# A change to a kernel

A Trainium2 kernel in raw Bass. Each change is traced through the code before it is run; then its result is given, and at the end why.

## The inputs

From the reference program:

~~~python
kernel_name = 'mk_conv_preact_d1_conv_nhwc768_9e1717'
_drawn_inputs = setup_inputs
def setup_inputs(seed: int = 0):
    np.random.seed(seed)
    _w = jnp.asarray
    def _rec_inputs():
        import jax
        import jax.numpy as jnp
        _gk = jax.random.key(seed)
        x = -0.0001538 + 1 * jax.random.normal(jax.random.fold_in(_gk, 1), (8, 32, 32, 768), jnp.float32)
        return x
    x = _rec_inputs()
    def _L0_conv_setup():
        import jax, jax.numpy as jnp
        import numpy as np
        B, Hs, Ws, DIM = (8, 32, 32, 768)
        NH, HD = (12, 64)
        def get_rel_pos(size, rel_pos):
            coords = jnp.arange(size)[:, None] - jnp.arange(size)[None, :] + (size - 1)
            return rel_pos[coords]
        key = jax.random.key(seed)
        ks = jax.random.split(key, 7)
        inv = 1.0 / np.sqrt(DIM)
        return {'x': jax.random.normal(ks[0], (B, Hs, Ws, DIM), jnp.float32), 'qkv_w': jax.random.normal(ks[1], (3 * DIM, DIM), jnp.float32) * inv, 'qkv_b': jax.random.normal(ks[2], (3 * DIM,), jnp.float32) * 0.02, 'proj_w': jax.random.normal(ks[3], (DIM, DIM), jnp.float32) * inv, 'proj_b': jax.random.normal(ks[4], (DIM,), jnp.float32) * 0.02, 'rel_pos_h': jax.random.normal(ks[5], (2 * Hs - 1, HD), jnp.float32) * 0.02, 'rel_pos_w': jax.random.normal(ks[6], (2 * Ws - 1, HD), jnp.float32) * 0.02}
    _L0_conv_all = _L0_conv_setup()
    _L0_conv_in = {k: v for k, v in _L0_conv_all.items() if k in ('qkv_w', 'qkv_b', 'proj_w', 'proj_b', 'rel_pos_h', 'rel_pos_w', )}
    del _L0_conv_all
    return {
        "x": x,
        "L0_conv_qkv_w": _L0_conv_in["qkv_w"],
        "L0_conv_qkv_b": _L0_conv_in["qkv_b"],
        "L0_conv_proj_w": _L0_conv_in["proj_w"],
        "L0_conv_proj_b": _L0_conv_in["proj_b"],
        "L0_conv_rel_pos_h": _L0_conv_in["rel_pos_h"],
        "L0_conv_rel_pos_w": _L0_conv_in["rel_pos_w"],
    }
def setup_inputs(seed=0):
    import zlib
    import numpy as np
    out = dict(_drawn_inputs(seed))
    spreads = {}
    factors = {'L0_conv_qkv_b': 2.739,
     'L0_conv_proj_b': 2.841,
     'L0_conv_rel_pos_h': 3.294,
     'L0_conv_rel_pos_w': 2.838}
    for name, (base, spread) in spreads.items():
        noise = np.random.default_rng([zlib.crc32(name.encode()), seed]).standard_normal(out[name].shape)
        drawn = base * np.exp(spread * noise) if base else spread * noise
        out[name] = jnp.asarray(drawn.astype(out[name].dtype))
    for name, factor in factors.items():
        out[name] = (out[name] * factor).astype(out[name].dtype)
    return out
~~~

## The kernel

This version passes the check below. Parts that the changes do not touch are left out, as marked.

~~~python
from contextlib import ExitStack
import numpy as np
import concourse.bass as bass
from concourse import mybir
F32 = mybir.dt.float32
F32R = mybir.dt.float32r
ACT = mybir.ActivationFunctionType
ALU = mybir.AluOpType
AX_X = mybir.AxisListType.X
P = 128
B, HS, WS, C = 8, 32, 32, 768
T = HS * WS
HALF = T // 2
NH, D = 12, 64
NPAIR = NH // 2
NIT = B * NPAIR
CB = C // P
KB = T // P
NREL = 2 * HS - 1
GROUP = C // 32
PER_GROUP = GROUP // CB
EPS = 1e-5
SCALE = float(D) ** -0.5
def positive(value):
    return not isinstance(value, int) or value > 0
def words(ap):
    return ap.bitcast(F32)
def project_qkv(nc, x_t, w_t, bias_cols, group_mean, qk_hi, qk_lo, v_rows):
    QK = 2 * CB
    VN = C // 2
    VG = 2 * (HALF // P)
    NG = QK + VG
    BANKS, SLOTS = 5, 4
    with ExitStack() as ctx:
        sb = lambda name, shape, dt: ctx.enter_context(nc.sbuf_tensor(name, shape, dt))
        sem = lambda name: ctx.enter_context(nc.semaphore(name))
# ... lines 37 to 40 left out
        x_raw = sb("x_raw", [P, CB, T], F32)
        out_slots = sb("out_slots", [P, SLOTS * (2 * HALF + VN)], F32)
        out_hi, out_lo = (out_slots[:, i * SLOTS * HALF:(i + 1) * SLOTS * HALF].rearrange("p (s t) -> p s t", s=SLOTS) for i in range(2))
        out_v = out_slots[:, 2 * SLOTS * HALF:].rearrange("p (s t) -> p s t", s=SLOTS)
        q_stages = [out_slots[:, at:at + 2 * C].rearrange("p (k n) -> p k n", k=2)
                    for at in (0, 2 * C, SLOTS * (2 * HALF + VN) - 2 * C)]
        kv_stages = [q_stages[2][:, i, :] for i in range(2)]
        bias = sb("bias", [P, QK], F32)
# ... lines 49 to 57 left out
        ps = ctx.enter_context(nc.psum_tensor("ps_qkv", [P, BANKS, HALF], F32))
        ps_stat = ctx.enter_context(nc.psum_tensor("ps_stat", [P, HALF], F32))
# ... lines 60 to 72 left out
        v_out = sem("v_out")
        qk_stored = [sem(f"qk_stored{i}") for i in range(SLOTS)]
        v_stored = [sem(f"v_stored{i}") for i in range(SLOTS)]
        block = ctx.enter_context(nc.Block())
        def q_part(tensor, c):
            return tensor[:, 2 * c:2 * c + 2, 0:C]
        def kv_part(tensor, c):
            n = 1 + c // CB
            return tensor[:, c % CB, n * C:(n + 1) * C]
        kv_scale = lambda c: SCALE if c < CB else 1.0
        @block.sync
        def _(sp):
            sp.dma_start(bias[:, :], bias_cols).then_inc(consts_in, 16)
            sp.dma_start(averager[:, :], group_mean).then_inc(consts_in, 16)
            x0 = x_t[0].rearrange("(p k) t -> p k t", k=CB)
            for c in range(2):
                ks = slice(c * CB // 2, (c + 1) * CB // 2)
                sp.dma_start(x_raw[:, ks, :], x0[:, ks, :]).then_inc(x0_in[c], 16)
            w_rows = w_t.rearrange("(p k) n -> p k n", k=CB)
            def load_kv(c):
                if c >= 2:
                    sp.wait_ge(kv_lo_done, c - 1)
                sp.dma_start(kv_stages[c % 2], kv_part(w_rows, c)).then_inc(wkv_in[c % 2], 16)
            for c in range(3):
                sp.dma_start(q_stages[c], q_part(w_rows, c)).then_inc(wq_in[c], 16)
            sp.wait_ge(q_lo_done, 3)
            load_kv(0)
            load_kv(1)
            def image(i, last):
                for h in range(2):
                    n = 2 * i + h
                    for g in range(QK):
                        sp.wait_ge(lo_out, n * QK + g + 1)
                        rows = slice((g % CB) * P, (g % CB + 1) * P)
                        cols = slice(h * HALF, (h + 1) * HALF)
                        s = g % SLOTS
                        sp.dma_start(qk_hi[g // CB][i, rows, cols], out_hi[:, s, :]).then_inc(qk_stored[s], 16)
                        sp.dma_start(qk_lo[g // CB][i, rows, cols], out_lo[:, s, :]).then_inc(qk_stored[s], 16)
                        first = isinstance(n, int) and n == 0
                        if first and g + 2 < 2 * CB:
                            load_kv(g + 2)
                        if h == 0 and g == (9 if first else 1) and not last:
                            sp.wait_ge(x_lo_done, 2 * i + 2)
                            sp.dma_start(x_raw[:, :, :], x_t[i + 1].rearrange("(p k) t -> p k t", k=CB)).then_inc(x_in, 16)
                    for g in range(VG):
                        sp.wait_ge(v_out, VG + n * VG + g + 1)
                        kb, c = h * (HALF // P) + g // 2, g % 2
                        dst = v_rows[i, c * (NPAIR // 2):(c + 1) * (NPAIR // 2), :, kb, :].rearrange("j p d -> p j d")
                        sp.dma_start(dst, out_v[:, g % SLOTS, :].rearrange("p (j d) -> p j d", d=P)).then_inc(v_stored[g % SLOTS], 16)
            image(0, False)
            with sp.Fori(1, B - 1) as i:
                image(i, False)
            image(B - 1, True)
            for s in range(SLOTS):
                sp.wait_ge(qk_stored[s], 32 * 2 * B * QK // SLOTS)
                sp.wait_ge(v_stored[s], 16 * 2 * B * VG // SLOTS)
        @block.scalar
        def _(act):
            act.sem_inc(v_out, VG)
            def split_kv_hi(c):
                act.wait_ge(wkv_in[c % 2], 16 * (c // 2 + 1))
                nc.scalar.activation(kv_part(w_hi, c), kv_stages[c % 2], ACT.Identity, scale=kv_scale(c)).then_inc(w_hi_done, 1)
            def deviation(i):
                act.wait_ge(var_ready, i + 1)
                nc.scalar.activation(std[:, :], gvar[:, :], ACT.Sqrt).then_inc(std_ready, 1)
            def split_hi(n, h):
                act.wait_ge(x_normed, n + 1)
                nc.scalar.activation(x_hi[:, h], x_raw[:, :, h * HALF:(h + 1) * HALF], ACT.Identity).then_inc(x_hi_done, 1)
            def image(i, last):
                split_hi(2 * i + 1, 1)
                for h in range(2):
                    n = 2 * i + h
                    if h == 1 and not last:
                        split_hi(2 * i + 2, 0)
                    for g in range(QK):
                        if isinstance(n, int) and n == 0:
                            split_kv_hi(g)
                        s = g % SLOTS
                        if positive(32 * (n * (QK // SLOTS) + g // SLOTS)):
                            act.wait_ge(qk_stored[s], 32 * (n * (QK // SLOTS) + g // SLOTS))
                        act.wait_ge(group_done, n * NG + g + 1)
                        nc.scalar.activation(out_hi[:, s, :].bitcast(F32R), ps[:, g % BANKS, :], ACT.Identity,
                                             bias=bias[:, g:g + 1]).then_inc(hi_out, 1)
                    for g in range(VG):
                        if g == (7 if isinstance(n, int) and n == 0 else 5) and h == 0 and not last:
                            deviation(i + 1)
                        if positive(16 * (n * (VG // SLOTS) + g // SLOTS)):
                            act.wait_ge(v_stored[g % SLOTS], 16 * (n * (VG // SLOTS) + g // SLOTS))
                        act.wait_ge(group_done, n * NG + QK + g + 1)
                        nc.scalar.activation(out_v[:, g % SLOTS, :], ps[:, (QK + g) % BANKS, 0:VN],
                                             ACT.Identity).then_inc(v_out, 1)
            for c in range(3):
                if c == 2:
                    deviation(0)
                act.wait_ge(wq_in[c], 16)
                nc.scalar.activation(q_part(w_hi, c), q_stages[c], ACT.Identity).then_inc(w_hi_done, 1)
            split_hi(0, 0)
            image(0, False)
            with act.Fori(1, B - 1) as i:
                image(i, False)
            image(B - 1, True)
        @block.gpsimd
        def _(pool):
            for c in range(3):
                pool.wait_ge(w_hi_done, c + 1)
                nc.gpsimd.tensor_tensor(q_part(w_lo, c), q_stages[c], words(q_part(w_hi, c)), ALU.subtract).then_inc(q_lo_done, 1)
        @block.vector
        def _(dve):
            dve.wait_ge(consts_in, 32)
            nc.vector.tensor_scalar(bias[:, CB:QK], bias[:, CB:QK], SCALE, None, ALU.mult).then_inc(dve_step, 1)
            def split_kv_lo(c):
                dve.wait_ge(w_hi_done, 3 + c + 1)
                nc.vector.scalar_tensor_tensor(kv_part(w_lo, c), kv_stages[c % 2], kv_scale(c), words(kv_part(w_hi, c)),
                                               ALU.mult, ALU.subtract).then_inc(kv_lo_done, 1)
            STEPS = 2 * CB + 6
            def statistics(i):
                base = 1 + i * STEPS
                first = isinstance(i, int) and i == 0
                if not first:
                    dve.wait_ge(x_in, 16 * i)
                for j in range(2 * CB):
                    if first and j % CB == 0:
                        dve.wait_ge(x0_in[j // CB], 16)
                    nc.vector.bn_stats(stats[:, j, :], x_raw[:, j // 2, (j % 2) * HALF:(j % 2 + 1) * HALF]).then_inc(dve_step, 1)
                dve.wait_ge(dve_step, base + 2 * CB)
                nc.vector.memset(spread[:, :], 0.0)
                nc.vector.bn_aggr(moments[:, :], stats[:, :, :].rearrange("p a b -> p (a b)")).then_inc(part_mean, 1)
            def group_variance(i):
                base = 1 + i * STEPS + 2 * CB
                dve.wait_ge(gmean_ps, i + 1)
                nc.vector.tensor_copy(gmean[:, :], ps_stat[:, 0:2]).then_inc(dve_step, 1)
                dve.wait_ge(dve_step, base + 1)
                nc.vector.tensor_tensor(shift[:, :], moments[:, :], gmean[:, :], ALU.subtract).then_inc(dve_step, 1)
                dve.wait_ge(dve_step, base + 2)
                nc.vector.tensor_tensor(spread[:, :], shift[:, :], shift[:, :], ALU.mult).then_inc(dve_step, 1)
                dve.wait_ge(dve_step, base + 3)
                nc.vector.tensor_tensor(spread[:, 1:2], spread[:, 0:1], moments[:, 1:2], ALU.add).then_inc(part_var, 1)
            def reciprocal_deviation(i):
                base = 1 + i * STEPS + 2 * CB + 3
                dve.wait_ge(gvar_ps, i + 1)
                nc.vector.tensor_scalar(gvar[:, :], ps_stat[:, 0:2], EPS, None, ALU.add).then_inc(var_ready, 1)
                dve.wait_ge(std_ready, i + 1)
                nc.vector.reciprocal(rstd[:, :], std[:, :]).then_inc(dve_step, 3)
            def normalise(n, h, i):
                dve.wait_ge(dve_step, 1 + (i + 1) * STEPS)
                if positive((n - 1) * NG):
                    dve.wait_ge(group_done, (n - 1) * NG)
                xh = x_raw[:, :, h * HALF:(h + 1) * HALF]
                nc.vector.tensor_scalar(xh, xh, gmean[:, 0:1], rstd[:, 1:2], ALU.subtract, ALU.mult).then_inc(x_normed, 1)
                dve.wait_ge(x_hi_done, n + 1)
                nc.vector.tensor_tensor(x_lo[:, h], xh, words(x_hi[:, h]), ALU.subtract).then_inc(x_lo_done, 1)
            def image(i, last):
                normalise(2 * i + 1, 1, i)
                for h in range(2):
# ... lines 227 to 229 left out
                    for g in range(QK):
                        s = g % SLOTS
                        first = isinstance(n, int) and n == 0
                        if first:
# ... lines 234 to 239 left out
                        nc.vector.scalar_tensor_tensor(out_lo[:, s, :].bitcast(F32R), ps[:, g % BANKS, :], bias[:, g:g + 1],
                                                       out_hi[:, s, :], ALU.add, ALU.subtract).then_inc(lo_out, 1)
                    if isinstance(n, int) and n == 0:
                        statistics(1)
# ... lines 244 to 255 left out
        def _(pe):
            def group_average(done, ready, col, i):
                pe.wait_ge(ready, i + 1)
                nc.tensor.matmul(ps_stat[:, 0:2], averager[:, :], col, start=True, stop=True).then_inc(done, 1)
            def image(i, last):
                for h in range(2):
                    n = 2 * i + h
                    pe.wait_ge(x_lo_done, n + 1)
                    for g in range(NG):
                        if isinstance(n, int) and n == 0 and g in (QK // 2, QK):
                            pe.wait_ge(kv_lo_done, CB if g < QK else 2 * CB)
                        if BANKS <= g < BANKS + QK:
                            pe.wait_ge(lo_out, n * QK + g - BANKS + 1)
                        else:
                            before = g - BANKS - QK if g >= BANKS else g - BANKS
                            pe.wait_ge(v_out, VG + n * VG + before + 1)
                        if g < QK:
                            out = ps[:, g % BANKS, :]
                            cols = slice(g * P, (g + 1) * P)
                            for k in range(CB):
                                a = [(w_hi, x_hi), (w_hi, x_lo), (w_lo, x_hi)]
                                for j, (w, x) in enumerate(a):
                                    last_mm = nc.tensor.matmul(out, w[:, k, cols], x[:, h, k, :],
                                                               start=(k == 0 and j == 0), stop=(k == CB - 1 and j == 2))
                        else:
                            t, c = (g - QK) // 2, (g - QK) % 2
                            out = ps[:, g % BANKS, 0:VN]
                            toks = slice(t * P, (t + 1) * P)
                            cols = slice(2 * C + c * VN, 2 * C + (c + 1) * VN)
                            for k in range(CB):
                                a = [(x_hi, w_hi), (x_hi, w_lo), (x_lo, w_hi)]
                                for j, (x, w) in enumerate(a):
                                    last_mm = nc.tensor.matmul(out, x[:, h, k, toks], w[:, k, cols],
                                                               start=(k == 0 and j == 0), stop=(k == CB - 1 and j == 2))
                        last_mm.then_inc(group_done, 1)
                        first = isinstance(n, int) and n == 0
                        if h == 0 and not last and g == (QK + 5 if first else QK - 2):
                            group_average(gmean_ps, part_mean, moments[:, :], i + 1)
                        if h == 0 and not last and g == (QK + 7 if first else QK + 2):
                            group_average(gvar_ps, part_var, spread[:, 0:2], i + 1)
            pe.wait_ge(consts_in, 32)
            group_average(gmean_ps, part_mean, moments[:, :], 0)
            group_average(gvar_ps, part_var, spread[:, 0:2], 0)
            pe.wait_ge(q_lo_done, 3)
            image(0, False)
            with pe.Fori(1, B - 1) as i:
                image(i, False)
            image(B - 1, True)
def attend(nc, qk_hi, qk_lo, v_pairs, rel_tables, one_hots, identity, rel_scratch, den_scratch, rec_scratch, o_pairs,
# ... lines 305 to 307 left out
    SLOTS = 4
    with ExitStack() as ctx:
        sb = lambda name, shape, dt: ctx.enter_context(nc.sbuf_tensor(name, shape, dt))
        pb = lambda name, shape: ctx.enter_context(nc.psum_tensor(name, shape, F32))
        sem = lambda name: ctx.enter_context(nc.semaphore(name))
        two = lambda name, shape, dt: [sb(f"{name}{i}", shape, dt) for i in range(2)]
# ... lines 314 to 323 left out
        rel = sb("rel", [P, T], F32)
        prob = sb("prob", [P, 2, SLOTS, T], F32)
        prob_sum = sb("prob_sum", [P, 2, T], F32)
        raw = sb("raw", [P, T], F32)
        den = sb("den", [P, T], F32)
# ... lines 329 to 358 left out
        wp_part = {n: k for k, n in enumerate((0, 1, 2, NIT - 3, NIT - 2, NIT - 1))}
        s_done, exp_done, pv_done = sem("s_done"), sem("exp_done"), sem("pv_done")
        sums = [sem("sum0"), sem("sum1")]
        den_done, den_out, rec_small, raw_out, o_done = (
            sem(n) for n in ("den_done", "den_out", "rec_small", "raw_out", "o_done"))
        block = ctx.enter_context(nc.Block())
        SCORES = 2 * KB
        TILES = 2 * 2 * KB
        TILE_AT = ((), (), (4, 5, 6, 7)) + 3 * ((0, 2, 3, 5, 6, 7),) + ((0, 2, 4, 6, 7), (0, 2, 4, 5, 6))
        PER_STEP = [len(at) for at in TILE_AT]
        FIRST_TILE = [sum(PER_STEP[:kb]) for kb in range(KB)]
        MEMSETS = 7
        def pairs(engine, pair):
            for n in range(3):
                pair(n, n % 2)
            with engine.Fori(1, NIT // 2 - 2) as j:
                pair(2 * j + 1, 1)
                pair(2 * j + 2, 0)
            for n in range(NIT - 3, NIT):
                pair(n, n % 2)
        def rel_rows(n, s, e, axis):
            if axis == 0:
                return rel[h_rows[e], :], q_hi[s][h_rows[e], e, :], q_lo[s][h_rows[e], e, :]
            high, low = (x[s][w_rows[e], e, :].rearrange("p (h w) -> p h w", w=WS) for x in (q_hi, q_lo))
            return rel[w_rows[e], :].rearrange("p (w h) -> p h w", h=HS), high, low
        def rel_low(engine, n, s, e, axis):
            raw_rows, high, low = rel_rows(n, s, e, axis)
            engine.wait_ge(rel_hi_done[e], 2 * n + axis + 1)
            engine.tensor_tensor(low, raw_rows, words(high), ALU.subtract).then_inc(rel_lo_done[e], 1)
        def before(n, end):
            return not isinstance(n, int) or n < end
        @block.sync
        def _(sp):
            def load_qp(n):
                for part, src in enumerate((q_hi_d, q_lo_d)):
                    sp.dma_start(words(qp[own[part], :, :]), src[n].rearrange("(e p) t -> p e t", e=2)).then_inc(qp_in, 16)
            sp.wait_ge(memsets, 1)
            for a, table in enumerate(rel_tables):
                for e in range(2):
                    sp.dma_start(offs[own[e], 0, a * D:a * D + NREL], table).then_inc(tables_in, 16)
            load_qp(0)
            for e in range(2):
                sp.dma_start(raw[own[e], :], one_hots).then_inc(consts_in, 16)
            sp.dma_start(ident[:, :], identity).then_inc(consts_in, 16)
            def load_high(n, s):
                for e in range(2):
                    for dst, src in ((q_hi, q_hi_d), (k_hi, k_hi_d)):
                        sp.dma_start(words(dst[s][own[e], e, :]), src[n][own[e], :]).then_inc(hi_in, 16)
            def load_low(n, s):
                for dst, src in ((q_lo, q_lo_d), (k_lo, k_lo_d)):
                    for e in range(2):
                        sp.dma_start(words(dst[s][own[e], e, :]), src[n][own[e], :]).then_inc(lo_v_in, 16)
            def load_v(n, s):
                sp.dma_start(v[s][:, :, :], v_pairs[n]).then_inc(lo_v_in, 16)
            def store_offs(n, s):
                for e in range(2):
                    sp.wait_ge(offs_out, 8 * n + 4 * (e + 1))
                    sp.dma_start(rel_scratch[s, e], offs[:, e, :]).then_inc(offs_stored, 16)
            def load_rel(n, s):
                sp.wait_ge(offs_stored, 32 * (n + 1))
                for a, rows in enumerate((h_rows, w_rows)):
                    for e in range(2):
                        src = bass.AP(rel_scratch.tensor, ((2 * s + e) * P + a * D) * T, [[T, HS], [T + WS, HS], [1, WS]])
                        sp.dma_start(rel[rows[e], :].rearrange("p (a b) -> p a b", b=WS), src).then_inc(rel_in, 16)
            def load_max_rows(n, s):
                sp.wait_ge(max_t_done, n + 1)
                for e in range(2):
                    dst = words(q_max[s][max_row[e], e, :]).rearrange("p (a b) -> p a b", b=P)
                    sp.dma_start(dst, words(mx_t[e * KB:(e + 1) * KB, :])).then_inc(max_rows_in, 16)
            def reshape_denominators(n):
                sp.wait_ge(den_out, n + 1)
                sp.dma_start(den_scratch, den[0:P:D, :]).then_inc(den_stored, 16)
                sp.wait_ge(den_stored, 16 * (n + 1))
                sp.dma_start(den_cols[:, :], den_scratch.rearrange("e (p j) -> (e p) j", j=2 * T // P)).then_inc(den_in, 16)
                sp.wait_ge(rec_small, n + 1)
                sp.dma_start(rec_scratch.rearrange("e (p j) -> (e p) j", j=2 * T // P), rec_cols[:, :]).then_inc(rec_stored, 16)
                if positive(n):
                    sp.wait_ge(o_done, n)
                sp.wait_ge(rec_stored, 16 * (n + 1))
                for e in range(2):
                    src = bass.AP(rec_scratch.tensor, e * T, [[0, D], [1, T]])
                    sp.dma_start(rec[own[e], :], src).then_inc(rec_in, 16)
            def store_o(n):
                sp.wait_ge(o_done, n + 1)
                sp.dma_start(o_pairs[n], o[:, :]).then_inc(o_stored, 16)
            sp.wait_ge(memsets, MEMSETS)
            load_high(0, 0)
            store_offs(0, 0)
            load_qp(1)
            load_rel(0, 0)
            load_low(0, 0)
            load_v(0, 0)
            store_offs(1, 1)
            load_qp(2)
            for e in range(2):
                sp.wait_ge(rel_lo_done[e], 2)
            load_rel(1, 1)
            load_max_rows(0, 0)
            def pair(n, s):
                if before(n, NIT - 1):
                    if positive(SCORES * n):
                        sp.wait_ge(s_done, SCORES * n)
                    load_high(n + 1, 1 - s)
                if before(n, NIT - 2):
                    store_offs(n + 2, s)
                if before(n, NIT - 1):
                    load_low(n + 1, 1 - s)
                    if positive(KB * n):
                        sp.wait_ge(pv_done, KB * n)
                    load_v(n + 1, 1 - s)
                if positive(n):
                    reshape_denominators(n - 1)
                if positive(n - 1):
                    store_o(n - 2)
                if before(n, NIT - 2):
                    for e in range(2):
                        sp.wait_ge(rel_lo_done[e], 2 * (n + 2))
                if isinstance(n, int):
                    k = wp_part[n]
                    if k > 0:
                        sp.wait_ge(wp_lo_done, k)
                    sp.dma_start(wp_raw[:, :], proj_w_t[k * P:(k + 1) * P, :]).then_inc(wp_in, 16)
                if before(n, NIT - 3):
                    load_qp(n + 3)
                if before(n, NIT - 2):
                    load_rel(n + 2, s)
                if before(n, NIT - 1):
                    load_max_rows(n + 1, 1 - s)
            pairs(sp, pair)
            store_o(NIT - 2)
            store_o(NIT - 1)
            sp.wait_ge(o_stored, 16 * NIT)
        @block.gpsimd
        def _(pool):
            def low_rows(n, s, axis):
                rel_low(pool, n, s, 1, axis)
                pool.wait_ge(rel_lo_done[1], 2 * n + axis + 1)
            nc.gpsimd.memset(offs[:, 0, 0:P], 0.0).then_inc(memsets, 1)
            nc.gpsimd.memset(ones[:, :], 1.0).then_inc(memsets, 1)
            for s in range(2):
                nc.gpsimd.memset(words(k_lo[s][:, :, :]), 0.0).then_inc(memsets, 1)
                nc.gpsimd.memset(words(q_max[s][:, :, :]), 0.0).then_inc(memsets, 1)
            nc.gpsimd.memset(mx[:, :], 0.0).then_inc(memsets, 1)
            pool.wait_ge(memsets, MEMSETS)
            low_rows(0, 0, 0)
            low_rows(0, 0, 1)
            def pair(n, s):
                for kb in range(1, KB):
                    if kb in (3, 4) and before(n, NIT - 1):
                        pool.wait_ge(sums[0], (KB - 1) * n + kb - 1)
                        low_rows(n + 1, 1 - s, kb - 3)
                    pool.wait_ge(exp_done, SCORES * n + 2 * kb + 1)
                    if kb == 1:
                        if positive(n):
                            pool.wait_ge(den_done, n)
                        nc.gpsimd.tensor_tensor(prob_sum[:, 0, :], prob[:, 0, 0, :], prob[:, 0, 1, :], ALU.add).then_inc(sums[0], 1)
                    else:
                        pool.wait_ge(sums[0], (KB - 1) * n + kb - 1)
                        nc.gpsimd.tensor_tensor(prob_sum[:, 0, :], prob_sum[:, 0, :], prob[:, 0, kb % SLOTS, :],
                                                ALU.add).then_inc(sums[0], 1)
            pairs(pool, pair)
        @block.scalar
        def _(act):
            act.wait_ge(tables_in, 16 * 4)
            nc.scalar.activation(table_hi[:, :], offs[:, 0, 0:P], ACT.Identity).then_inc(table_hi_done, 1)
            act.wait_ge(tables_done, 1)
            def copy_offs(n, chunks=range(4)):
                for c in chunks:
                    e, half = c // 2, c % 2
                    act.wait_ge(offs_done, 4 * n + c + 1)
                    if half == 0 and positive(n):
                        act.wait_ge(offs_stored, 32 * n)
                    cols = slice(half * HALF, (half + 1) * HALF)
                    nc.scalar.activation(offs[own[0], e, cols], aux[own[0], cols], ACT.Identity).then_inc(offs_out, 1)
                    nc.scalar.activation(offs[own[1], e, :].rearrange("p (w h) -> p h w", h=HS)[:, half * HS // 2:(half + 1) * HS // 2, :],
                                         aux[own[1], cols].rearrange("p (h w) -> p h w", w=WS), ACT.Identity).then_inc(offs_out, 1)
            def rel_high(n, s):
                act.wait_ge(rel_in, 64 * (n + 1))
                for axis in range(2):
                    raw_rows, high, _ = rel_rows(n, s, 1, axis)
                    nc.scalar.activation(high, raw_rows, ACT.Identity).then_inc(rel_hi_done[1], 1)
            def copy_q(n, s):
                act.wait_ge(hi_in, 16 * 4 * (n + 1))
                for e in range(2):
                    nc.scalar.activation(q_max[s][own[e], e, :], words(q_hi[s][own[e], e, :]), ACT.Identity).then_inc(q_copied, 1)
            def copy_output(n):
                act.wait_ge(pv_done, KB * (n + 1))
                if positive(n):
                    act.wait_ge(o_done, n)
                nc.scalar.activation(raw[:, :], ps_o[:, :], ACT.Identity).then_inc(raw_out, 1)
            def copy_denominators(n):
                act.wait_ge(den_done, n + 1)
                if positive(n):
                    act.wait_ge(den_stored, 16 * n)
                nc.scalar.activation(den[:, :], aux[:, :], ACT.Identity).then_inc(den_out, 1)
            copy_offs(0)
            act.wait_ge(consts_in, 16 * 3)
            for s in range(2):
                for e in range(2):
                    nc.scalar.activation(k_hi[s][own[1 - e], e, :], raw[own[1 - e], :], ACT.Identity).then_inc(one_hots_out, 1)
            copy_offs(1)
            rel_high(0, 0)
            copy_q(0, 0)
            def exp(n, kb, e):
                act.wait_ge(s_done, SCORES * n + 2 * kb + e + 1)
                if positive(KB * n + kb - SLOTS + 1):
                    act.wait_ge(pv_done, KB * n + kb - SLOTS + 1)
                    summed = max(kb - SLOTS, 1) if kb >= SLOTS else kb - SLOTS + 1
                    act.wait_ge(sums[e], (KB - 1) * n + summed)
                nc.scalar.activation(prob[:, e, kb % SLOTS, :], ps_s[:, e, :], ACT.Exp).then_inc(exp_done, 1)
            def pair(n, s):
                for kb in range(KB):
                    for e in range(2):
                        if kb == 0 and before(n, NIT - 2):
                            copy_offs(n + 2, (e,))
                        exp(n, kb, e)
                    if kb == 0 and positive(n):
                        copy_output(n - 1)
                    if kb == 0 and before(n, NIT - 2):
                        copy_offs(n + 2, (2, 3))
                    if kb == 1 and positive(n):
                        copy_denominators(n - 1)
                    if kb == 2 and before(n, NIT - 1):
                        rel_high(n + 1, 1 - s)
                    if kb == 3 and before(n, NIT - 1):
                        copy_q(n + 1, 1 - s)
                    if kb == 5 and isinstance(n, int):
                        k = wp_part[n]
                        act.wait_ge(wp_in, 16 * (k + 1))
                        nc.scalar.activation(wp_hi[:, k, :], wp_raw[:, :], ACT.Identity).then_inc(wp_hi_done, 1)
            pairs(act, pair)
            copy_output(NIT - 1)
        @block.vector
        def _(dve):
            dve.wait_ge(table_hi_done, 1)
            nc.vector.tensor_tensor(table_lo[:, :], offs[:, 0, 0:P], words(table_hi[:, :]), ALU.subtract).then_inc(tables_done, 1)
            dve.wait_ge(memsets, MEMSETS)
            for s in range(2):
                for e in range(2):
                    nc.vector.memset(words(k_lo[s][max_row[e], e, :]), 1.0).then_inc(ones_rows, 1)
            def split_rel(n, s):
                dve.wait_ge(rel_in, 64 * (n + 1))
                if positive(SCORES * (n - 1)):
                    dve.wait_ge(s_done, SCORES * (n - 1))
                for axis in range(2):
                    raw_rows, high, _ = rel_rows(n, s, 0, axis)
                    nc.vector.tensor_copy(high, raw_rows).then_inc(rel_hi_done[0], 1)
                for axis in range(2):
                    rel_low(dve, n, s, 0, axis)
            def row_max(n, t):
                dve.wait_ge(tile_done, TILES * n + t + 1)
                if t == 0 and positive(n):
                    dve.wait_ge(max_ready, n)
                nc.vector.reduce_max(half_max[:, t:t + 1], aux[:, (t % 2) * HALF:(t % 2 + 1) * HALF], AX_X).then_inc(max_done, 1)
            def negate_max(n):
                dve.wait_ge(max_done, TILES * (n + 1))
                if positive(n):
                    dve.wait_ge(max_t_ps, n)
                nc.vector.reduce_max(mx[:, 0:2 * KB], half_max[:, :].rearrange("p (t h) -> p t h", h=2), AX_X).then_inc(max_ready, 1)
                dve.wait_ge(max_t_ps, n + 1)
                if positive(n):
                    dve.wait_ge(max_rows_in, 32 * n)
                nc.vector.tensor_scalar(mx_t[:, :], aux[0:2 * KB, 0:P], -1.0, None, ALU.mult).then_inc(max_t_done, 1)
            def add(n, kb):
                dve.wait_ge(exp_done, SCORES * n + 2 * kb + 2)
                if kb == 1:
                    if positive(n):
                        dve.wait_ge(den_done, n)
                    nc.vector.tensor_tensor(prob_sum[:, 1, :], prob[:, 1, 0, :], prob[:, 1, 1, :], ALU.add).then_inc(sums[1], 1)
                else:
                    dve.wait_ge(sums[1], (KB - 1) * n + kb - 1)
                    nc.vector.tensor_tensor(prob_sum[:, 1, :], prob_sum[:, 1, :], prob[:, 1, kb % SLOTS, :],
                                            ALU.add).then_inc(sums[1], 1)
            def invert_denominators(n):
                dve.wait_ge(den_in, 16 * (n + 1))
                if positive(n):
                    dve.wait_ge(rec_stored, 16 * n)
                nc.vector.reciprocal(rec_cols[:, :], den_cols[:, :]).then_inc(rec_small, 1)
            def normalise(n):
                dve.wait_ge(rec_in, 32 * (n + 1))
                dve.wait_ge(raw_out, n + 1)
                if positive(n):
                    dve.wait_ge(o_stored, 16 * n)
                nc.vector.tensor_tensor(o[:, :], raw[:, :], rec[:, :], ALU.mult).then_inc(o_done, 1)
            split_rel(0, 0)
            for u in range(2 * KB):
                dve.wait_ge(tile_done, 2 * (u + 1))
                nc.vector.reduce_max(half_max[:, 2 * u:2 * u + 2], ps_s[:, u % 2, :].rearrange("p (h t) -> p h t", h=2),
                                     AX_X).then_inc(max_done, 2)
            negate_max(0)
            def pair(n, s):
                if positive(n):
                    add(n - 1, KB - 2)
                    add(n - 1, KB - 1)
                if positive(n - 1):
                    normalise(n - 2)
                if before(n, NIT - 1):
                    split_rel(n + 1, 1 - s)
                for kb in range(1, KB):
                    tiles = range(FIRST_TILE[kb], FIRST_TILE[kb] + PER_STEP[kb]) if before(n, NIT - 1) else ()
                    for t in tiles[:-1]:
                        row_max(n + 1, t)
                    if 2 <= kb < KB - 1:
                        add(n, kb - 1)
                    for t in tiles[-1:]:
                        row_max(n + 1, t)
                    if kb == 4 and positive(n):
                        invert_denominators(n - 1)
                    if kb == 6 and isinstance(n, int):
                        k = wp_part[n]
                        dve.wait_ge(wp_hi_done, k + 1)
                        nc.vector.tensor_tensor(wp_lo[:, k, :], wp_raw[:, :], words(wp_hi[:, k, :]),
                                                ALU.subtract).then_inc(wp_lo_done, 1)
                if before(n, NIT - 1):
                    negate_max(n + 1)
            pairs(dve, pair)
            add(NIT - 1, KB - 2)
            add(NIT - 1, KB - 1)
            normalise(NIT - 2)
            dve.wait_ge(den_done, NIT)
            dve.wait_ge(o_done, NIT - 1)
            nc.vector.reciprocal(rec[:, :], aux[:, :]).then_inc(last_rec, 1)
            dve.wait_ge(last_rec, 1)
            dve.wait_ge(raw_out, NIT)
            dve.wait_ge(o_stored, 16 * (NIT - 1))
            nc.vector.tensor_tensor(o[:, :], raw[:, :], rec[:, :], ALU.mult).then_inc(o_done, 1)
        @block.tensor
        def _(pe):
            def offsets(n, chunks=range(4)):
                pe.wait_ge(qp_in, 32 * (n + 1))
                for c in chunks:
                    e, half = c // 2, c % 2
                    cols = slice(half * HALF, (half + 1) * HALF)
                    if c < 2:
                        if positive(n - 1):
                            pe.wait_ge(max_t_done, n - 1)
                        elif isinstance(n, int) and n == 1:
                            pe.wait_ge(offs_out, 8)
                    else:
                        pe.wait_ge(offs_out, 8 * n + 2 * (c - 1))
                    nc.tensor.matmul(aux[:, cols], table_hi[:, :], qp[:, e, cols], start=True, stop=False)
                    nc.tensor.matmul(aux[:, cols], table_lo[:, :], qp[:, e, cols], start=False, stop=True).then_inc(offs_done, 1)
            def max_tile(n, s, t):
                e, qb, half = t // (2 * KB), t // 2 % KB, t % 2
                if t == 0:
                    if before(n, NIT - 1):
                        pe.wait_ge(offs_out, 8 * (n + 2))
                    if positive(n - 1):
                        pe.wait_ge(den_out, n - 1)
                    pe.wait_ge(hi_in, 16 * 4 * (n + 1))
                if t >= 2:
                    pe.wait_ge(max_done, TILES * n + t - 1)
                if t % (2 * KB) == 0:
                    pe.wait_ge(rel_hi_done[e], 2 * (n + 1))
                mm = nc.tensor.matmul(aux[:, half * HALF:(half + 1) * HALF], q_hi[s][:, e, qb * P:(qb + 1) * P],
                                      k_hi[s][:, e, half * HALF:(half + 1) * HALF], start=True, stop=True)
                mm.then_inc(tile_done, 1)
            def transpose_max(n):
                pe.wait_ge(max_ready, n + 1)
                nc.tensor.transpose(aux[:, 0:P], mx[:, :], ident[:, :]).then_inc(max_t_ps, 1)
            def scores(n, s, e, kb, j):
                keys = slice(kb * P, (kb + 1) * P)
                if j == 0:
                    if kb == 0 and e == 0:
                        pe.wait_ge(lo_v_in, 16 * 5 * (n + 1))
                        for i in range(2):
                            pe.wait_ge(rel_lo_done[i], 2 * (n + 1))
                        pe.wait_ge(q_copied, 2 * (n + 1))
                    if positive(SCORES * n + 2 * (kb - 1) + e + 1):
                        pe.wait_ge(exp_done, SCORES * n + 2 * (kb - 1) + e + 1)
                if j == 2 and kb == 0 and e == 0:
                    pe.wait_ge(max_rows_in, 32 * (n + 1))
                k, q = ((k_hi, q_hi), (k_hi, q_lo), (k_lo, q_max))[j]
                for half in range(2):
                    cols = slice(half * HALF, (half + 1) * HALF)
                    mm = nc.tensor.matmul(ps_s[:, e, cols], k[s][:, e, keys], q[s][:, e, cols],
                                          start=(j == 0), stop=(j == 2))
                if j == 2:
                    mm.then_inc(s_done, 1)
            def values(n, s, kb):
                pe.wait_ge(exp_done, SCORES * n + 2 * kb + 2)
                for half in range(2):
                    for e in range(2):
                        cols = slice(half * HALF, (half + 1) * HALF)
                        mm = nc.tensor.matmul(ps_o[own[e], cols], v[s][:, kb, own[e]], prob[:, e, kb % SLOTS, cols],
                                              start=(kb == 0), stop=(kb == KB - 1))
                mm.then_inc(pv_done, 1)
            def denominators(n):
                if before(n, NIT - 3):
                    pe.wait_ge(offs_out, 8 * (n + 4))
                if before(n, NIT - 1):
                    pe.wait_ge(max_t_done, n + 2)
                for e in range(2):
                    pe.wait_ge(sums[e], (KB - 1) * (n + 1))
                for half in range(2):
                    for e in range(2):
                        cols = slice(half * HALF, (half + 1) * HALF)
                        mm = nc.tensor.matmul(aux[own[e], cols], ones[:, :], prob_sum[:, e, cols], start=True, stop=True)
                mm.then_inc(den_done, 1)
            pe.wait_ge(tables_done, 1)
            offsets(0)
            offsets(1)
            pe.wait_ge(memsets, MEMSETS)
            pe.wait_ge(one_hots_out, 4)
            pe.wait_ge(ones_rows, 4)
            pe.wait_ge(hi_in, 16 * 4)
            for u in range(2 * KB):
                e, qb = u // KB, u % KB
                if qb == 0:
                    pe.wait_ge(rel_hi_done[e], 2)
                if u >= 2:
                    pe.wait_ge(max_done, 2 * (u - 1))
                for half in range(2):
                    cols = slice(half * HALF, (half + 1) * HALF)
                    mm = nc.tensor.matmul(ps_s[:, u % 2, cols], q_hi[0][:, e, qb * P:(qb + 1) * P], k_hi[0][:, e, cols],
                                          start=True, stop=True)
                mm.then_inc(tile_done, 2)
            transpose_max(0)
            def first_step(n, s):
                more = before(n, NIT - 2)
                for e in range(2):
                    scores(n, s, e, 0, 0)
                    scores(n, s, e, 0, 1)
                if more:
                    offsets(n + 2, (0,))
                if positive(n):
                    values(n - 1, 1 - s, KB - 1)
                scores(n, s, 0, 0, 2)
                if more:
                    offsets(n + 2, (1, 2))
                scores(n, s, 1, 0, 2)
            def step(n, s, kb):
                t = FIRST_TILE[kb]
                def tile(place):
                    nonlocal t
                    if place in TILE_AT[kb] and before(n, NIT - 1):
                        max_tile(n + 1, 1 - s, t)
                        t += 1
                for i in range(6):
                    tile(i)
                    if kb == 1 and i == 3 and before(n, NIT - 2):
                        offsets(n + 2, (3,))
                    scores(n, s, i // 3, kb, i % 3)
                tile(6)
                if kb == 1 and positive(n):
                    pe.wait_ge(raw_out, n)
                values(n, s, kb - 1)
                if kb == 1 and positive(n):
# ... lines 807 to 810 left out
            def pair(n, s):
                first_step(n, s)
                for kb in range(1, KB):
                    step(n, s, kb)
# ... lines 815 to 817 left out
def project_out(nc, x_t, o_pairs, w_hi, w_lo, v_bias_cols, bias_cols, out_t):
    with ExitStack() as ctx:
        sb = lambda name, shape, dt: ctx.enter_context(nc.sbuf_tensor(name, shape, dt))
        sem = lambda name: ctx.enter_context(nc.semaphore(name))
# ... lines 822 to 828 left out
        ps = ctx.enter_context(nc.psum_tensor("ps_y", [P, CB, HALF], F32))
# ... lines 830 to 837 left out
        def _(sp):
            def load_o(i, h):
                cols = slice(h * HALF, (h + 1) * HALF)
                sp.dma_start(o_raw[:, h], o_pairs[i].rearrange("j p t -> p j t")[:, :, cols]).then_inc(o_in[h], 16)
            def load_x(i, h):
                cols = slice(h * HALF, (h + 1) * HALF)
                sp.dma_start(x_res[:, h], x_t[i].rearrange("(k p) t -> p k t", p=P)[:, :, cols]).then_inc(x_in[h], 16)
            load_o(0, 0)
            sp.dma_start(v_bias[:, :], v_bias_cols).then_inc(bias_in, 16)
            sp.dma_start(bias[:, :], bias_cols).then_inc(bias_in, 16)
            load_o(0, 1)
            load_x(0, 0)
            load_x(0, 1)
            def image(i, last):
                for h in range(2):
                    n = 2 * i + h
                    for g in range(CB):
                        sp.wait_ge(y_done, n * CB + g + 1)
                        sp.dma_start(out_t[i, g * P:(g + 1) * P, h * HALF:(h + 1) * HALF], y[:, g, :]).then_inc(y_stored[g], 16)
                    if not last:
                        sp.wait_ge(o_lo_done, n + 1)
                        load_o(i + 1, h)
                        load_x(i + 1, h)
            image(0, False)
            with sp.Fori(1, B - 1) as i:
                image(i, False)
            image(B - 1, True)
            for g in range(CB):
                sp.wait_ge(y_stored[g], 16 * 2 * B)
        @block.scalar
        def _(act):
            act.wait_ge(bias_in, 32)
            def split_hi(i, h, n):
                act.wait_ge(o_in[h], 16 * (i + 1))
                if not (isinstance(n, int) and n < 2):
                    act.wait_ge(block_done, (n - 1) * CB)
                for k in range(CB):
                    nc.scalar.activation(o_hi[:, h, k, :], o_raw[:, h, k, :], ACT.Identity,
                                         bias=v_bias[:, k:k + 1]).then_inc(o_hi_done, 1)
            split_hi(0, 0, 0)
            split_hi(0, 1, 1)
            with act.Fori(0, B - 1) as i:
                for h in range(2):
                    split_hi(i + 1, h, 2 * i + 2 + h)
        @block.vector
        def _(dve):
            dve.wait_ge(bias_in, 32)
            def split_lo(n, h):
                for k in range(CB):
                    dve.wait_ge(o_hi_done, n * CB + k + 1)
                    op = nc.vector.scalar_tensor_tensor(o_lo[:, h, k, :], o_raw[:, h, k, :], v_bias[:, k:k + 1],
                                                        words(o_hi[:, h, k, :]), ALU.add, ALU.subtract)
                op.then_inc(o_lo_done, 1)
            def finish(i, n, h):
                for g in range(CB):
                    dve.wait_ge(block_done, n * CB + g + 1)
                    if g == 0:
                        dve.wait_ge(x_in[h], 16 * (i + 1))
                    if positive(16 * n):
                        dve.wait_ge(y_stored[g], 16 * n)
                    nc.vector.scalar_tensor_tensor(y[:, g, :], ps[:, g, :], bias[:, g:g + 1], x_res[:, h, g, :],
                                                   ALU.add, ALU.add).then_inc(y_done, 1)
            split_lo(0, 0)
            split_lo(1, 1)
            def image(i):
                for h in range(2):
                    finish(i, 2 * i + h, h)
                    split_lo(2 * i + h + 2, h)
            image(0)
            with dve.Fori(1, B - 1) as i:
                image(i)
            for h in range(2):
                finish(B - 1, 2 * (B - 1) + h, h)
        @block.tensor
        def _(pe):
            def image(i, first):
                for h in range(2):
                    n = 2 * i + h
                    pe.wait_ge(o_lo_done, n + 1)
                    for g in range(CB):
                        if not (first and h == 0):
                            pe.wait_ge(y_done, (n - 1) * CB + g + 1)
                        cols = slice(g * P, (g + 1) * P)
                        for k in range(CB):
                            for j, (w, o) in enumerate(((w_hi, o_hi), (w_hi, o_lo), (w_lo, o_hi))):
                                mm = nc.tensor.matmul(ps[:, g, :], w[:, k, cols], o[:, h, k, :],
                                                      start=(k == 0 and j == 0), stop=(k == CB - 1 and j == 2))
                        mm.then_inc(block_done, 1)
            image(0, True)
            with pe.Fori(1, B) as i:
                image(i, False)
def build(nc, io):
    scratch = lambda name, shape: nc.dram_tensor(name, shape, F32, kind="Internal").ap()
# ... lines 931 to 940 left out
    with ExitStack() as ctx:
        wp_hi, wp_lo = (ctx.enter_context(nc.sbuf_tensor(name, [P, CB, C], F32R)) for name in ("wp_hi", "wp_lo"))
# ... lines 943 to 946 left out
def shape_constants():
    q = np.arange(P) // PER_GROUP
    token = np.arange(T)
    j = np.arange(HS)[:, None]
    return {
        "group_mean": (q[:, None] == q[None, :]).astype(np.float32) / PER_GROUP,
        "one_hots": np.concatenate([HS - 1 - j == token // WS, WS - 1 - j == token % WS]).astype(np.float32),
        "identity": np.eye(P, dtype=np.float32),
    }
def kernel(x, L0_conv_qkv_w, L0_conv_qkv_b, L0_conv_proj_w, L0_conv_proj_b, L0_conv_rel_pos_h, L0_conv_rel_pos_w):
# ... lines 957 to 972 left out
    io = {n: nc.dram_tensor(n, a.shape, F32, kind="ExternalInput").ap() for n, a in arrays.items()}
    io["out_t"] = nc.dram_tensor("out_t", (B, C, T), F32, kind="ExternalOutput").ap()
# ... lines 975 to 979 left out
~~~

## The check

Each version is built for the chip and then run in the instruction-level simulator with its race detector on. The run must end, and the outputs must be finite and agree with the reference within bounds. A version can fail by a data race, a semaphore race, a deadlock, NaN or inf, wrong values, a read of memory that it has not written, or a refusal by the build. The simulator fills memory that was never written with NaN and refuses most reads of bytes that still belong to an earlier tile. The race detector takes semaphore waits and drains, with what follows from them, as order. Queue order serves between TensorE's matmuls and transposes, except in the row-tile case below; on another engine it does not order a compute instruction's write after an earlier compute instruction's read, whatever the distance. It also counts as data races, when nothing orders them, two engines on one PSUM bank and 32-partition quadrant, reads included; two matmuls from different row tiles of one tiling mode into one bank and quadrant; and two Pool instructions in which different Q7 cores both read or both write the same 16 partitions, the cores being counted from each operand's start partition. A wait on an engine's compute instruction covers its earlier compute instructions. Most reads of SBUF or PSUM bytes last written under another tensor's name are refused, padding included.

## Change 1, to the kernel above

~~~diff
--- before.py
+++ after.py
@@ -505,17 +505,19 @@
             def pair(n, s):
                 for kb in range(1, KB):
                     if kb in (3, 4) and before(n, NIT - 1):
-                        pool.wait_ge(sums[0], (KB - 1) * n + kb - 1)
+                        for e in range(2):
+                            pool.wait_ge(sums[e], (KB - 1) * n + kb - 1)
                         low_rows(n + 1, 1 - s, kb - 3)
-                    pool.wait_ge(exp_done, SCORES * n + 2 * kb + 1)
-                    if kb == 1:
-                        if positive(n):
-                            pool.wait_ge(den_done, n)
-                        nc.gpsimd.tensor_tensor(prob_sum[:, 0, :], prob[:, 0, 0, :], prob[:, 0, 1, :], ALU.add).then_inc(sums[0], 1)
-                    else:
-                        pool.wait_ge(sums[0], (KB - 1) * n + kb - 1)
-                        nc.gpsimd.tensor_tensor(prob_sum[:, 0, :], prob_sum[:, 0, :], prob[:, 0, kb % SLOTS, :],
-                                                ALU.add).then_inc(sums[0], 1)
+                    for e in range(2):
+                        pool.wait_ge(exp_done, SCORES * n + 2 * kb + e + 1)
+                        if kb == 1:
+                            if positive(n):
+                                pool.wait_ge(den_done, n)
+                            nc.gpsimd.tensor_tensor(prob_sum[:, e, :], prob[:, e, 0, :], prob[:, e, 1, :], ALU.add).then_inc(sums[e], 1)
+                        else:
+                            pool.wait_ge(sums[e], (KB - 1) * n + kb - 1)
+                            nc.gpsimd.tensor_tensor(prob_sum[:, e, :], prob_sum[:, e, :], prob[:, e, kb % SLOTS, :],
+                                                    ALU.add).then_inc(sums[e], 1)
             pairs(pool, pair)
         @block.scalar
         def _(act):
@@ -619,16 +621,6 @@
                 if positive(n):
                     dve.wait_ge(max_rows_in, 32 * n)
                 nc.vector.tensor_scalar(mx_t[:, :], aux[0:2 * KB, 0:P], -1.0, None, ALU.mult).then_inc(max_t_done, 1)
-            def add(n, kb):
-                dve.wait_ge(exp_done, SCORES * n + 2 * kb + 2)
-                if kb == 1:
-                    if positive(n):
-                        dve.wait_ge(den_done, n)
-                    nc.vector.tensor_tensor(prob_sum[:, 1, :], prob[:, 1, 0, :], prob[:, 1, 1, :], ALU.add).then_inc(sums[1], 1)
-                else:
-                    dve.wait_ge(sums[1], (KB - 1) * n + kb - 1)
-                    nc.vector.tensor_tensor(prob_sum[:, 1, :], prob_sum[:, 1, :], prob[:, 1, kb % SLOTS, :],
-                                            ALU.add).then_inc(sums[1], 1)
             def invert_denominators(n):
                 dve.wait_ge(den_in, 16 * (n + 1))
                 if positive(n):
@@ -647,20 +639,13 @@
                                      AX_X).then_inc(max_done, 2)
             negate_max(0)
             def pair(n, s):
-                if positive(n):
-                    add(n - 1, KB - 2)
-                    add(n - 1, KB - 1)
                 if positive(n - 1):
                     normalise(n - 2)
                 if before(n, NIT - 1):
                     split_rel(n + 1, 1 - s)
                 for kb in range(1, KB):
                     tiles = range(FIRST_TILE[kb], FIRST_TILE[kb] + PER_STEP[kb]) if before(n, NIT - 1) else ()
-                    for t in tiles[:-1]:
-                        row_max(n + 1, t)
-                    if 2 <= kb < KB - 1:
-                        add(n, kb - 1)
-                    for t in tiles[-1:]:
+                    for t in tiles:
                         row_max(n + 1, t)
                     if kb == 4 and positive(n):
                         invert_denominators(n - 1)
@@ -672,8 +657,6 @@
                 if before(n, NIT - 1):
                     negate_max(n + 1)
             pairs(dve, pair)
-            add(NIT - 1, KB - 2)
-            add(NIT - 1, KB - 1)
             normalise(NIT - 2)
             dve.wait_ge(den_done, NIT)
             dve.wait_ge(o_done, NIT - 1)
~~~

### Trace

1. Hunks in order.
   - Pool `pair`: the pre-`low_rows` wait covers `sums[0]` and `sums[1]`. The sum code loops over `e`, touching `prob_sum[:, e]`, `prob[:, e, slot]`, `exp_done`, `den_done` and `sums[e]`.
   - Vector: `add` is deleted, and with it its own waits on `exp_done`, `den_done` and `sums[1]`.
   - Vector `pair`: the two leading adds and the mid-step add go. The `row_max` loops merge into one over `tiles`.
   - Vector tail: the two last adds go.

2. Are the Pool operands produced before they are read? ScalarE does `exp(n, kb, e)` in order kb, then e, each incrementing `exp_done` by 1. The Pool wait is `SCORES * n + 2 * kb + e + 1`, with SCORES 16.
   - n=0, kb=1, e=1: the wait is 4, so slots 0 and 1 of e=1 (exps 2 and 4) are written.
   - n=10, kb=4, e=0: the wait is 169, which is exactly that exp.
   - n=NIT-1=47, kb=7, e=1: the wait is 768, the last exp.
   
   The operands are fp32 SBUF, three-operand elementwise with equal shapes [128, 1024]. GpSimd may do this fp32 add, and PSUM is not involved. `prob_sum[:, 1, :]` is first written by the kb=1 add with no read of itself, so nothing unwritten is read.

3. Is the `prob_sum[:, 1]` chain ordered on Pool, where queue order does not hold a write after a read? For kb≥2, `pool.wait_ge(sums[e], (KB - 1) * n + kb - 1)` waits for the preceding add of the same e. At n=0, kb=2 the value is 1, from the kb=1 add; at n=10, kb=7 it is 76, from kb=6. At kb=1 and n>0, `den_done >= n` follows the PE reads in `denominators(n-1)`, which itself waits both sums at 7n. So the old reader and the old Pool writers are all behind it.

4. Does the slot reuse in `prob` still hold? ScalarE waits `sums[e], (KB - 1) * n + summed`.
   - kb=4 overwrites slot 0: `summed` is 1, and the kb=1 add consumed slots 0 and 1.
   - kb=5: 1, the same add. kb=6: 2. kb=7: 3.
   - n≥1, kb=0: -3, which is 7(n-1)+4, the add of kb=4 that used slot 0. kb=3: 0, the full count 7n.
   
   The counts match for e=1, since Pool increments `sums[1]` once per kb, seven per pair, as Vector did. Only one engine increments each `sums[e]`, so no other increment can meet the waits.

5. Do different Q7 cores meet on one partition block? The adds start at partition 0 over all 128 partitions, so among themselves each core keeps its block. `low_rows` acts on a sub-range `h_rows[1]` or `w_rows[1]`, whose start partition may move blocks to another core. The Trainium skill's GPSIMD page says consecutive Pool instructions are not a barrier between the cores and that a completion wait is needed where one reads partitions that a different core wrote in the preceding one.
   
   Before `low_rows` at kb=3 both `sums` are waited at 7n+2, so the e=0 and e=1 adds of kb=2 are complete; at kb=4 the value is 7n+3, after both adds of kb=3. Had only `sums[0]` been waited, the e=1 add could still be in flight, but the new loop includes it. After `low_rows`, `pool.wait_ge(rel_lo_done[1], 2 * n + axis + 1)` (with its n one higher) separates the next adds.

6. Can Pool, now in series over e, form a cycle? At pair n, kb=3, Pool waits `rel_hi_done[1]` from `rel_high(n+1)`, which ScalarE issues after exp(n,2,1). That exp needs `sums[1]` at 7(n-1)+6, which lies in the previous Pool pair.
   - `rel_high(n+1)` needs `load_rel(n+1)`, issued in sync pair n-1 after `reshape_denominators(n-2)`. That needs `den_done` n-1, hence sums of pair n-2, and `rec_small` from Vector pair n-1 at kb=4. Vector reaches it through tiles of PE pair n-1. These need exps up to about kb=4 of pair n-1, hence Pool adds at kb=1 of pair n-1. All lie before Pool pair n.
   - exp(n,7,1) needs Pool's kb=3 add, which follows `low_rows` axis 0; `rel_high(n+1)` was issued at kb=2, so it is ahead.
   - Pool kb=1 waits `den_done` n: PE `denominators(n-1)` needs sums 7n (Pool pair n-1 finished), `max_t_done` n+1 (Vector's end of pair n-1), and `offs_out` 8(n+3). For that last one ScalarE copies chunks 2 and 3 after kb=0, with chunk 3 issued by PE in step kb=1 before the sums are needed.
   
   The call site of `denominators` lies in left-out lines of `step`, which the diff leaves unchanged. No cycle appears in the printed lines.

7. Did other Vector writes rely on the removed waits? With the adds gone Vector can run earlier.
   - `split_rel(n+1)` overwrites q_hi and q_lo rows read by scores of n-1; it waits `s_done, SCORES * n` itself. For n=0 the buffer is fresh.
   - `half_max`: `row_max(n+1, 0)` waits `max_ready` n+1, so the read by `negate_max(n)` is done.
   - `mx` waits `max_t_ps`; `mx_t` waits `max_rows_in`.
   - `normalise(n-2)` waits `rec_in`, `raw_out` and `o_stored`; `rec_cols` waits `rec_stored`; `wp_lo` waits `wp_hi_done`.
   
   Each keeps its own wait, none through the adds.

8. Did other engines rely on `sums[1]` as a sign of Vector's progress? PE `denominators(n)` writes `aux`, which Vector reads in `row_max` and `negate_max` of n+1. Formerly add(n,7) came after those on Vector. PE also has `pe.wait_ge(max_t_done, n + 2)` for n<47; for n=47, `max_t_done` 48 was already met before the last `load_max_rows`, which scores of pair 47 wait for.
   
   ScalarE's aux reads: `offsets(n+2)` chunk 0 waits `max_t_done` n+1, so Vector's reads of tiles n precede ScalarE's. The next `max_tile(n+1, 0)` waits `offs_out` 8(n+3) and `den_out` n, so ScalarE's reads precede Vector's. The bank conflict question closes on these. ScalarE's `raw` overwrite waits `o_done`; its q_hi rows differ from Vector's, and its exps already waited on `s_done`.

9. Vector tail: `normalise(NIT-2)` has its waits, then `den_done` NIT=48 needs sums 336 on both, delivered by Pool pair 47. `o_done` NIT-1 protects `rec`. The merged `row_max` loop covers the same t values: kb=2 gives 0..3 and kb=7 gives 27..31; kb=1 is empty. The `()` case for n=47 iterates zero times.

10. Values: the same fp32 adds in the same order on another engine, so results differ at most negligibly. The riskiest new access is the e=1 Pool add next to `low_rows`, closed by `pool.wait_ge(sums[e], (KB - 1) * n + kb - 1)` over both e. The remaining doubt is in the left-out lines. The forecast is a pass.

Verdict before the run: it passes the check (chance of passing: 91 in 100).

### Result

The version passed the check. It also gave the right result on a Trainium2 chip.

## Why change 1 passed

A near version failed with a data race:

~~~text
RaceCondition: Serialization hazard (Pool instruction with Q7 core 2 reading SBUF partitions 32-47 then Pool instruction with Q7 core 0 reading SBUF partitions 32-47): the earlier instruction is Pool instruction #24 and engine Pool is only synchronized with Pool instructions through #23 when the current instruction issues; two Q7 cores both reading, or both writing, the same 16 SBUF partitions at the same time can corrupt data and hang the Pool engine (seen on trn2 hardware). Make the Pool engine wait for the earlier instruction's completion before it issues the current one.
Earlier instruction:
[cut]
~~~

From that version to this one:

~~~diff
--- before.py
+++ after.py
@@ -506,5 +506,6 @@
                 for kb in range(1, KB):
                     if kb in (3, 4) and before(n, NIT - 1):
-                        pool.wait_ge(sums[0], (KB - 1) * n + kb - 1)
+                        for e in range(2):
+                            pool.wait_ge(sums[e], (KB - 1) * n + kb - 1)
                         low_rows(n + 1, 1 - s, kb - 3)
                     for e in range(2):
~~~

The easiest break is on Pool, where `low_rows` follows the sums. Each sum reads all 128 partitions from partition 0, while `low_rows` uses only the e=1 rows of one axis. The settled rule, which the message also applies, counts cores from the operand's start, so the same 16 partitions can fall to different cores. The Trainium skill's GPSIMD page adds that consecutive Pool instructions are no barrier between cores.

In the unchanged kernel Pool did only the e=0 sums, so waiting on `sums[0]` covered the last Pool add. Now the e=1 add comes after the e=0 add and increments `sums[1]`. The near version waited only on `sums[0]`. Its message has core 2 reading partitions 32-47, then core 0 reading them, with Pool synchronized through #23 but not #24. Likely #24 is the e=1 add and the later instruction is in `low_rows`, since core 0 reading 32-47 implies a start at partition 32.

`for e in range(2):` with `pool.wait_ge(sums[e], (KB - 1) * n + kb - 1)` closes it: both counts are 7n+2 at kb=3 and 7n+3 at kb=4. Afterwards `pool.wait_ge(rel_lo_done[1], 2 * n + axis + 1)` separates `low_rows` from the next adds.

The trace in hindsight. Step 5 decided it: it saw that with only `sums[0]` waited "the e=1 add could still be in flight", which is the near version's fault as its message shows it. The start rows of `h_rows` and `w_rows` are left out, so step 5 rightly said "may move blocks"; the message supports a start at partition 32. Step 6 rested on the left-out call of `denominators` in `step`, and its walk of the dependencies was partial; the passing run settles that no deadlock arises there in the simulator, and the chip run gave the right result. The counts in steps 2 to 4 and 7 to 9 recompute, among them 768, 76 and 336.

To carry over. When work moves onto Pool next to an instruction whose operands start at another partition, check that the wait before that instruction covers the last Pool instruction now issued, not only the one it covered before.
